# A change to a kernel

A Trainium2 kernel in raw Bass. Each change is traced through the code before it is run; then its result is given, and at the end why.

## The inputs

From the reference program:

~~~python
kernel_name = 'mk_adaln_d1_jaxref_r8_61d2ea'
~~~

The reference program's inputs, by name, type and shape:

~~~text
L0_attn_x: float32 [4, 512, 128]
L0_attn_Wd_q_w: float32 [128, 64]
L0_attn_Wd_q_b: float32 [64]
L0_attn_Wu_q_w: float32 [64, 128]
L0_attn_Wu_q_b: float32 [128]
L0_attn_Wq_r_w: float32 [64, 128]
L0_attn_Wq_r_b: float32 [128]
L0_attn_Wk_r_w: float32 [128, 128]
L0_attn_Wk_r_b: float32 [128]
L0_attn_Wd_kv_w: float32 [128, 64]
L0_attn_Wd_kv_b: float32 [64]
L0_attn_Wu_k_w: float32 [64, 128]
L0_attn_Wu_k_b: float32 [128]
L0_attn_Wu_v_w: float32 [64, 128]
L0_attn_Wu_v_b: float32 [128]
L0_attn_Wo_w: float32 [128, 128]
L0_attn_Wo_b: float32 [128]
L0_ffn_Wg: float32 [128, 8]
L0_ffn_W1: float32 [8, 128, 512]
L0_ffn_b1: float32 [8, 512]
L0_ffn_W2: float32 [8, 512, 128]
L0_ffn_b2: float32 [8, 128]
L0_c: float32 [4, 128]
L0_wmod: float32 [128, 768]
~~~

## The kernel

This version passes the check below. Parts that the changes do not touch are left out, as marked.

~~~python
import numpy as np
import concourse.bass as bass
from concourse import mybir
from contextlib import ExitStack
NB, L, D = 4, 512, 128
NT = NB * L
NH, HD = 16, 8
DC = 64
TC = L // 128
NS = NB * NH // 4
NE, FF, CAP = 8, 512, 2
TOP = NT * CAP // NE
FC = FF // 128
SC = TOP // 128
SCALE = 1.0 / 12.0
# ... lines 16 to 21 stand in the diff
EXACT = 10
EXP_BANKS = [(4, 5)[n] if n < 2 else (4, 5, 7)[(n + 1) % 3] for n in range(2 * 2 * TC)]
TURN_BANKS, LAST_TURN = (0, 2), 2
A_BANKS = (0, 3)
CHUNKS, SLOT_BANK = ((0, 2), (2, NE)), (2, 6)
M_GA, M_SB, M_CB, M_GB = range(4)
def build(nc, t, out):
# ... lines 29 to 32 left out
    ds = bass.ds
    qs_dram = nc.dram_tensor("q_parts", [NB, len(PART_Q), 2, HD, 8, L], bf16, kind="Internal").ap()
    ks_dram = nc.dram_tensor("k_parts", [NB, len(PART_Q), 2, HD, 8, L], bf16, kind="Internal").ap()
    rows_dram = nc.dram_tensor("rows", [NT, HW], fp32, kind="Internal").ap()
    ctx = ExitStack()
    with ctx:
        def sb(name, shape, dt=fp32):
            return ctx.enter_context(nc.sbuf_tensor(name, shape, dt))
        def sem(name):
            return ctx.enter_context(nc.semaphore(name))
# ... lines 43 to 50 stand in the diff
        cos_t = sb("cos_t", [D, L])
        sin_t = sb("sin_t", [D, L])
        wo = sb("wo", [D, D])
        wg = sb("wg", [D, NE])
        ident = sb("ident", [128, 128])
        se = sb("se", [D, 4, NB])
        modcol = sb("modcol", [D, 4, NB])
        modrow = sb("modrow", [128, NB, 4 * D])
        wo_g = sb("wo_g", [D, NB, D])
# ... lines 60 to 65 stand in the diff
        Vall = sb("Vall", [128, NB, 4, TC, 32])
        QB, KB = (sb(n, [128, 4, 2, L], bf16) for n in ("QB", "KB"))
# ... lines 68 to 70 left out
        big = sb("big", [128, 2 * 4 * TC * L])
        PT = big[:, :].rearrange("p (u j c q) -> p u j c q", u=2, j=4, c=TC)
        VA = sb("VA", [128, 2, TC, 4, 32])
# ... lines 74 to 76 left out
        def carve():
            at = [0]
            def view(*shape, dt=fp32):
                n = int(np.prod(shape)) * (4 if dt in (fp32, i32) else 2) // 4
                v = big[:, at[0]:at[0] + n]
                at[0] += n
                assert at[0] <= 2 * 4 * TC * L
                v = v if dt == fp32 else v.bitcast(dt)
                names = "abcd"[:len(shape)]
                return v.rearrange(f"p ({' '.join(names)}) -> p {' '.join(names)}", **dict(zip(names, shape)))
# ... lines 87 to 93 stand in the diff
        def flat(buf, letters):
            axes = " ".join(letters)
            return buf[:].rearrange(f"p {axes} -> p ({axes})")
        x2 = X
        aT = flat(QB, "abt")[:, 0:4 * L].bitcast(fp32).rearrange("p (u t) -> p u t", t=L)
        xn2 = flat(KB, "abt")[:, 0:4 * L].bitcast(fp32).rearrange("p (u c d) -> p u c d", u=2, c=TC)
# ... lines 100 to 102 left out
        sgn, mag = (rw_place[:, i * 2 * NB * D:(i + 1) * 2 * NB * D].rearrange("p (b j d) -> p b j d", b=NB, j=2)
# ... lines 104 to 108 left out
        view = carve()
# ... lines 110 to 123 left out
        view = carve()
# ... lines 125 to 129 left out
        iota32, tok16 = sb("iota32", [128, 32], fp16), sb("tok16", [128, NSEG], fp16)
        tok32, warm = sb("tok32", [128, NSEG]), sb("warm", [128, 1])
# ... lines 132 to 143 stand in the diff
        s_kad, s_kh, s_kr, s_km, s_kl = (sem(n) for n in ("s_kad", "s_kh", "s_kr", "s_km", "s_kl"))
        s_qh, s_qr, s_qm, s_ql = (sem(n) for n in ("s_qh", "s_qr", "s_qm", "s_ql"))
        w_k = [sem(f"w_k{u}") for u in range(2)]
        w_q = [sem(f"w_q{u}") for u in range(2)]
        s_one = sem("s_one")
        s_gate = sem("s_gate")
        l_g = [sem(f"l_g{r}") for r in range(4)]
        l_e = [sem(f"l_e{r}") for r in range(4)]
        s_mx, s_mxd, s_mt, s_mn, s_pp, s_parts = (
            sem(n) for n in ("s_mx", "s_mxd", "s_mt", "s_mn", "s_pp", "s_parts"))
        s_sc, s_ex, s_va, s_pv, s_oe, s_ot, s_rs, s_no = (
            sem(n) for n in ("s_sc", "s_ex", "s_va", "s_pv", "s_oe", "s_ot", "s_rs", "s_no"))
        s_prep, s_gp, s_xb = sem("s_prep"), sem("s_gp"), sem("s_xb")
        s_aT, s_aTe, s_y, s_x2 = (sem(n) for n in ("s_aT", "s_aTe", "s_y", "s_x2"))
        s_st2, s_v2, s_r2, s_xn2, s_xm2, s_h2 = (
            sem(n) for n in ("s_st2", "s_v2", "s_r2", "s_xn2", "s_xm2", "s_h2"))
        s_h2t, s_h2e, s_lg, s_gl, s_ge, s_g1, s_g = (
            sem(n) for n in ("s_h2t", "s_h2e", "s_lg", "s_gl", "s_ge", "s_g1", "s_g"))
        s_gr = sem("s_gr")
        w_out, w_row = sem("w_out"), sem("w_row")
        w_gb = sem("w_gb")
        l_top = sem("l_top")
        s_cnt, s_tot, s_cand, s_sig, s_sel, s_selp, s_tk = (
            sem(n) for n in ("s_cnt", "s_tot", "s_cand", "s_sig", "s_sel", "s_selp", "s_tk"))
        s_one_a, s_one_t = sem("s_one_a"), sem("s_one_t")
        s_tok = sem("s_tok")
        s_next, s_reach, s_found = sem("s_next"), sem("s_reach"), sem("s_found")
        s_one_ab, s_slot, s_idx, s_ones = sem("s_one_ab"), sem("s_slot"), sem("s_idx"), sem("s_ones")
        l_w1 = [sem(f"l_w1_{u}") for u in range(2)]
        l_w2 = [sem(f"l_w2_{u}") for u in range(2)]
        g_in = [sem(f"g_in{u}") for u in range(2)]
        w_sc = [sem(f"w_sc{u}") for u in range(2)]
        s_gt, s_gx, s_gg, s_up, s_gelu, s_dn, s_yb, s_yo = (
            sem(n) for n in ("s_gt", "s_gx", "s_gg", "s_up", "s_gelu", "s_dn", "s_yb", "s_yo"))
        block = ctx.enter_context(nc.Block())
        def max_bank(u, n):
            return 2 * ((u + n + (n >= TC)) % 2)
        @block.sync
# ... lines 182 to 215 stand in the diff
                        b = slice(q, q + 1) if isinstance(q, int) else ds(q, 1)
                        src = part[b, :, half, :, 2 * r:2 * r + 2, :]
                        rows = slice(64 * half, 64 * half + PR)
                        sp.dma_start(buf[rows, r], src.rearrange("o j d i t -> (o j) d (i t)")).then_inc(l_g[r], 16)
            def load_max(s, r):
                sp.wait_ge(s_parts, s + 1)
                for half in range(2):
                    for p in range(3):
                        at = 64 * half + PR + p
                        sp.dma_start(QB[at:at + 1, r].rearrange("p i q -> p (i q)"),
                                     mxp[8 * half:8 * half + 8, r % 2, p, :]).then_inc(l_e[r], 16)
            def step(q, r, more_group=True):
                s = q * 4 + r
                if more_group:
                    sp.wait_ge(s_sc, 16 * s)
                    load_group(q + (r + 3) // 4, (r + 3) % 4)
                load_max(s + 1, (r + 1) % 4)
            store_parts(0, 0)
            sp.wait_ge(s_one, 1)
# ... lines 235 to 242 stand in the diff
            load_max(0, 0)
            load_group(0, 3)
            for u in range(2):
                sp.wait_ge(w_k[u], 16 + 96)
                sp.wait_ge(w_q[u], 16 + 96)
            step(0, 0, more_group=False)
# ... lines 249 to 256 left out
            sp.wait_ge(s_gate, 2)
            for b in range(NB):
                sp.dma_start(
                    rows_dram[b * L:(b + 1) * L, D + NE:HW].rearrange("(c p) d -> p c d", p=128),
                    modrow[:, b:b + 1, M_GB * D:(M_GB + 1) * D].to_broadcast([128, TC, D])).then_inc(w_gb, 16)
            for b in range(NB):
                sp.wait_ge(s_x2, b + 1)
                sp.dma_start(out[b].rearrange("(c p) d -> p c d", p=128),
                             x2[:, b * TC:(b + 1) * TC, :]).then_inc(w_out, 16)
            sp.wait_ge(s_gr, NB)
            sp.wait_ge(s_h2, NB)
            sp.dma_start(rows_dram[:, 0:D + NE].rearrange("(n p) d -> p n d", p=128), rw[:]).then_inc(w_row, 16)
            def load_expert(e, u):
                if isinstance(e, int):
                    a, b = t["w1"][e], t["w2"][e]
                else:
                    a = t["w1"][ds(e, 1)].rearrange("o h f -> (o h) f")
                    b = t["w2"][ds(e, 1)].rearrange("o f h -> (o f) h")
                    sp.wait_ge(s_up, (e - 1) * FC)
                sp.dma_start(w1s[:, u, :], a).then_inc(l_w1[u], 16)
                if not isinstance(e, int):
                    sp.wait_ge(s_dn, (e - 1) * 2)
                sp.dma_start(w2s[:, u, :, :], b.rearrange("(c p) h -> p c h", p=128)).then_inc(l_w2[u], 16)
            load_expert(0, 0)
            load_expert(1, 1)
            with sp.Fori(1, NE // 2) as it:
                for u in range(2):
                    load_expert(it * 2 + u, u)
        @block.gpsimd
        def _(pool):
            for s_ in (s_kt, s_qt, s_kf, s_u, s_qad, s_qf):
                pool.sem_inc(s_, 1)
# ... lines 289 to 304 stand in the diff
            def parts_q(b, u, more=True):
                pool.wait_ge(s_qad, b + 2)
                pool.wait_ge(s_u, b + 2)
                nc.gpsimd.tensor_tensor(qf[:], qad[:], qu[:], ALU.add).then_inc(s_qf, 1)
                pool.wait_ge(s_qf, b + 2)
                pool.wait_ge(s_qh, b + 1)
                nc.gpsimd.tensor_tensor(qr[:], qf[:], qp[:, u, 0, :], ALU.subtract).then_inc(s_qr, 1)
                if more:
                    rotate_q(b + 1)
                pool.wait_ge(s_qm, b + 1)
                nc.gpsimd.tensor_tensor(qp[:, u, 2, :], qr[:], qp[:, u, 1, :], ALU.subtract).then_inc(s_ql, 1)
            rotate_q(0)
            with pool.Fori(0, NB // 2 - 1) as it:
                parts_q(it * 2, 0)
                parts_q(it * 2 + 1, 1)
            parts_q(NB - 2, 0)
            parts_q(NB - 1, 1, more=False)
            pool.wait_ge(s_prep, 2)
            def values(s, u):
# ... lines 324 to 333 stand in the diff
                pool.wait_ge(s_mn, s + 1)
                pool.sem_inc(s_held, 1)
                nc.gpsimd.tensor_copy(mxp[:, u, 0, :], mxn[:]).then_inc(s_pp, 1)
                pool.wait_ge(s_pp, 3 * s + 1)
                nc.gpsimd.tensor_tensor(mxr[:], mxn[:], mxp[:, u, 0, :], ALU.subtract).then_inc(s_pp, 1)
                pool.wait_ge(s_pp, 3 * s + 2)
                pool.sem_inc(s_held, 1)
                nc.gpsimd.tensor_copy(mxp[:, u, 1, :], mxr[:]).then_inc(s_pp, 1)
# ... lines 342 to 357 stand in the diff
                max_parts(it * 2 + 2, 0)
            values(14, 0)
            max_parts(15, 1)
            def rstd_2(b):
                t4 = slice(b * TC, (b + 1) * TC)
                pool.wait_ge(s_v2, b + 1)
                nc.gpsimd.tensor_tensor(rstd2[:, t4], var2[:, t4], mhalf[:, 0:TC], ALU.pow).then_inc(s_r2, 1)
            def rows_2(b):
                pool.wait_ge(s_xn2, b + 1)
                rows = rw[:, b * TC:(b + 1) * TC, 0:D]
                scale, shift = (modrow[:, b:b + 1, m * D:(m + 1) * D].to_broadcast([128, TC, D]) for m in (M_CB, M_SB))
                nc.gpsimd.tensor_tensor(rows, xn2[:, b % 2], scale, ALU.mult).then_inc(s_xm2, 1)
                pool.wait_ge(s_xm2, b + 1)
                nc.gpsimd.tensor_tensor(rows, rows, shift, ALU.add).then_inc(s_h2, 1)
# ... lines 372 to 394 left out
            def scatter(e):
                if e > 0:
                    pool.wait_ge(w_sc[(e - 1) % 2], (e - 1) // 2 * 64 + 64)
                for c in range(SC):
                    if c % (SC // 2) == 0:
                        pool.wait_ge(s_yo, 2 * e + c // (SC // 2) + 1)
                    pool.indirect_dma_start(
                        out=out_rows, out_offset=bass.IndirectOffsetOnAxis(ap=idx[:, e, c:c + 1], axis=0),
                        in_=ys[:, e % 2, c, :], in_offset=None, compute_op=ALU.add).then_inc(w_sc[e % 2], 16)
# ... lines 404 to 420 left out
        def _(act):
            act.wait_ge(l_c, 32)
# ... lines 423 to 463 stand in the diff
                    act.wait_ge(s_parts, s)
                nc.scalar.activation(mxn[:], ps[0:16, 7, 0:128], ACT.Copy).then_inc(s_mn, 1)
            def out_copy(s):
                act.wait_ge(s_pv, s + 1)
                if not (isinstance(s, int) and s == 0):
                    act.wait_ge(s_ot, s)
                nc.scalar.activation(osb[:], ps[:, 6, :], ACT.Copy).then_inc(s_oe, 1)
            def gates_out(b):
                act.wait_ge(s_gl, b + 1)
                cols = slice(b * TC * NE, (b + 1) * TC * NE)
                nc.scalar.activation(ge[:, cols], ps[:, 1, cols], ACT.Exp, scale=-1.0).then_inc(s_ge, 1)
            def step(s, u, prev=True, more_max=True, last=False):
                for n in range(16):
# ... lines 477 to 485 left out
                    if n == 0 and not (isinstance(s, int) and s < 2):
                        act.wait_ge(s_pv, s - 1)
                    act.wait_ge(s_sc, 16 * s + n + 1)
# ... lines 489 to 494 stand in the diff
            with act.Fori(1, NS // 2 - 1) as it:
                step(it * 2, 0)
                step(it * 2 + 1, 1)
            step(14, 0)
            step(15, 1, more_max=False, last=True)
# ... lines 500 to 502 left out
            nc.scalar.activation(tok32[:], tok16[:], ACT.Copy).then_inc(s_tok, 1)
            act.wait_ge(s_ones, 1)
            nc.scalar.activation(warm[:], ones[:, 0:1], ACT.Gelu)
            for n, (first, last) in enumerate(CHUNKS):
# ... lines 507 to 515 left out
                nc.scalar.activation(slots[0:16, cols], ps[0:16, SLOT_BANK[n], cols], ACT.Copy).then_inc(s_slot, 1)
            act.wait_ge(l_top, 16 * 8)
            def gelu(e, u):
                if not (isinstance(e, int) and e < 2):
                    act.wait_ge(s_dn, (e - 1) * 2)
                for f in range(FC):
                    act.wait_ge(s_up, e * FC + f + 1)
                    bias = b1c[:, e, f:f + 1] if isinstance(e, int) else b1c[:, ds(e, 1), f]
                    nc.scalar.activation(hid[:, u, f, :], ps[:, 1 + f, :], ACT.Gelu, bias=bias).then_inc(s_gelu, 1)
# ... lines 525 to 530 left out
        def _(dve):
            dve.wait_ge(s_silu, 1)
            nc.vector.tensor_scalar_add(se[:, 1, :], se[:, 0, :], 1.0).then_inc(s_silu, 1)
            dve.wait_ge(s_silu, 2)
            nc.vector.reciprocal(se[:, 2, :], se[:, 1, :]).then_inc(s_silu, 1)
            dve.wait_ge(s_silu, 3)
            nc.vector.tensor_tensor(se[:, 3, :], se[:, 2, :], cT[:], ALU.mult).then_inc(s_silu, 1)
            def moments(b):
                t4 = slice(b * TC, (b + 1) * TC)
                dve.wait_ge(l_x[b], 16)
                for n in range(b * TC, (b + 1) * TC):
                    ins = nc.vector.bn_stats(stat[:, n, :], X[:, n, :])
                ins.then_inc(s_stat, 1)
                dve.wait_ge(s_stat, 2 * b + 1)
                for n in range(b * TC, (b + 1) * TC):
# ... lines 546 to 558 stand in the diff
            nc.vector.tensor_copy(modcol[:, 0:4:2, :], cols[:, 0:4:2, :]).then_inc(s_modc, 1)
# ... lines 560 to 598 stand in the diff
                                               op0=ALU.add, op1=ALU.mult)
                nc.vector.scalar_tensor_tensor(out=kss[:], in0=ps[:, 3, :], scalar=bcol[:, 6:7], in1=sin_t[:],
                                               op0=ALU.add, op1=ALU.mult).then_inc(s_kt, 1)
            def parts_k(b, u, more=True):
                dve.wait_ge(s_kt, b + 2)
                nc.vector.tensor_tensor(kad[:], kcs[:], kss[:], ALU.add).then_inc(s_kad, 1)
                dve.wait_ge(s_kad, b + 1)
                dve.wait_ge(s_kc, b + 1)
                nc.vector.scalar_tensor_tensor(out=kf[:], in0=ps[:, 5, :], scalar=bcol[:, 4:5], in1=kad[:],
                                               op0=ALU.add, op1=ALU.add).then_inc(s_kf, 1)
                dve.wait_ge(s_qAB, b + 1)
# ... lines 610 to 612 left out
                nc.vector.scalar_tensor_tensor(out=qss[:], in0=ps[:, 7, :], scalar=bcol[:, 3:4], in1=sin_t[:],
                                               op0=ALU.add, op1=ALU.mult).then_inc(s_qt, 1)
# ... lines 615 to 617 left out
                dve.wait_ge(s_kh, b + 1)
                nc.vector.tensor_tensor(kr[:], kf[:], kp[:, u, 0, :], ALU.subtract).then_inc(s_kr, 1)
# ... lines 620 to 623 left out
                dve.wait_ge(s_km, b + 1)
                nc.vector.tensor_tensor(kp[:, u, 2, :], kr[:], kp[:, u, 1, :], ALU.subtract).then_inc(s_kl, 1)
            def normed(s, bank):
# ... lines 627 to 630 left out
                dst = (An[:, s // 4, :, s % 4, :] if isinstance(s, int) else
# ... lines 632 to 644 left out
            def step(s, u, prev=True, more_max=True):
# ... lines 646 to 650 left out
            def residual(b):
                t4 = range(b * TC, (b + 1) * TC)
# ... lines 653 to 833 left out
            def gated(e, u):
                b2v = b2r[:, e:e + 1, :] if isinstance(e, int) else b2r[:, ds(e, 1), :]
                for h in range(2):
                    tiles = slice(h * SC // 2, (h + 1) * SC // 2)
                    dve.wait_ge(s_dn, e * 2 + h + 1)
                    nc.vector.tensor_tensor(yb[:, u, tiles], ps[:, 5 + h, 0:TOP // 2].rearrange("p (c d) -> p c d", d=D),
                                            b2v.to_broadcast([128, SC // 2, D]), ALU.add).then_inc(s_yb, 1)
# ... lines 841 to 845 left out
                    nc.vector.tensor_tensor(ys[:, u, tiles], yb[:, u, tiles], gg[:, u, tiles],
                                            ALU.mult).then_inc(s_yo, 1)
# ... lines 848 to 860 left out
        def _(pe):
            mm = nc.tensor.matmul
            pe.wait_ge(s_silu, 4)
# ... lines 864 to 922 stand in the diff
                if n == 0:
                    pe.wait_ge(l_g[r], (q + 1) * 64)
                if n == TC + 1:
                    if not (isinstance(s, int) and s < 4):
                        pe.wait_ge(s_no, s - 3)
                elif not (isinstance(s, int) and 8 * s + n < 2):
# ... lines 929 to 934 left out
            def max_turn(s, u):
# ... lines 936 to 938 left out
                nc.tensor.transpose(ps[0:16, 7, 0:128], mx[:, u, :], ident[:]).then_inc(s_mt, 1)
            def exp_unit(q, r, n):
# ... lines 941 to 944 left out
                if n == 4:
                    pe.wait_ge(s_mn, min(s + 2, NS) if isinstance(s, int) else s + 2)
# ... lines 947 to 1019 left out
            def beside_14(n):
                for at, stage, b in ((0, turn_a, 0), (1, turn_a, 1), (2, project, 0), (3, turn_a, 2),
                                     (4, project, 1), (6, project, 2)):
                    if n == at:
                        stage(b)
# ... lines 1025 to 1031 stand in the diff
                    if n == 1 and turn:
                        max_turn(s + 1, 1 - u)
                    if n == 4 and prev2:
# ... lines 1035 to 1037 left out
                    exp_unit(q, r, 2 * n)
                    exp_unit(q, r, 2 * n + 1)
                    if prev:
# ... lines 1041 to 1056 stand in the diff
            step(0, 2)
            step(0, 3)
            with pe.Fori(1, NB - 1) as q:
                for r in range(4):
                    step(q, r)
            step(3, 0)
# ... lines 1063 to 1069 stand in the diff
                    out_turn(13, LAST_TURN)
                if n == 6:
# ... lines 1072 to 1090 left out
            nc.tensor.transpose(ps[:, 3, 0:128], g_en[:].rearrange("p e n -> p (e n)"), ident[:]).then_inc(s_lg, 1)
            pe.wait_ge(l_top, 16 * 8)
            with pe.Fori(0, ROUNDS // 5) as it:
                for v in range(5):
                    pe.wait_ge(s_cnt, it * 5 + v + 1)
# ... lines 1096 to 1136 left out
            def down(e, u):
                pe.wait_ge(s_gelu, e * FC + FC)
                pe.wait_ge(l_w2[u], (e // 2 + 1) * 16)
                for c in range(SC):
                    h, at = c // (SC // 2), c % (SC // 2)
# ... lines 1142 to 1172 left out
def kernel(**inputs):
# ... lines 1174 to 1176 left out
    order = np.array([(8 * half + h8) * HD + d for half in range(2) for d in range(HD) for h8 in range(8)])
    swapped = order ^ 1
    vorder = np.array([(8 * half + 2 * g + i) * HD + d
                       for g in range(4) for i in range(2) for half in range(2) for d in range(HD)])
    none = np.zeros((DC, D), np.float32)
    cos, sin = tables()
    part = np.arange(128)
    seg = part // (128 // NE)
    arrays = {
# ... lines 1186 to 1192 stand in the diff
        "bcol": np.stack([np.concatenate([a["Wd_q_b"], a["Wd_kv_b"]]), a["Wu_q_b"][order], a["Wq_r_b"][order],
                          a["Wq_r_b"][swapped], a["Wu_k_b"][order], a["Wk_r_b"][order], a["Wk_r_b"][swapped]], 1),
        "brow": np.stack([a["Wu_v_b"][vorder], a["Wo_b"]]),
        "cos": cos[order], "sin": sin[order],
        "wo": a["Wo_w"][vorder, :],
# ... lines 1198 to 1203 left out
        "scale_t": np.tile(2.0 ** (2 * np.arange(ROUNDS - 1, -1, -1)), (128, 1)).astype(np.float32),
        "cand_t": np.tile(np.append(np.array([1, 2, 3, 0]) * 4 ** np.arange(ROUNDS - 1, -1, -1)[:, None], [[0] * 4], 0),
                          (128, 1, 1)).astype(np.int32),
        "iota32": np.tile(np.arange(32), (128, 1)).astype(np.float16),
# ... lines 1208 to 1217 left out
~~~

## The check

Each version is built for the chip and then run in the instruction-level simulator with its race detector on. The run must end, and the outputs must be finite and agree with the reference within bounds. A version can fail by a data race, a semaphore race, a deadlock, NaN or inf, wrong values, a read of memory that it has not written, or a refusal by the build. The simulator fills memory that was never written with NaN and refuses most reads of bytes that still belong to an earlier tile.

## Change 1, to the kernel above

~~~diff
--- before.py
+++ after.py
@@ -16,6 +16,7 @@
 EPS = 1e-5
 PART_Q = [0, 0, 0, 1, 1, 2]
 PART_K = [1, 0, 2, 0, 1, 0]
+ONE_PAIR = float(np.uint32(0x3F803F80).view(np.float32))
 PR = 8 * len(PART_Q)
 HW = D + NE + D
 ROUNDS = 15
@@ -43,8 +44,10 @@
         X = sb("X", [128, NB * TC, D])
         cT = sb("cT", [D, NB])
         wmod = sb("wmod", [D, 6 * D])
-        w_x = sb("w_x", [D, 3 * D])
+        w_x = sb("w_x", [D, 2 * D])
         w_ct = sb("w_ct", [128, 5 * D])
+        wdT = sb("wdT", [128, D])
+        wc = sb("wc", [D, 5 * D])
         bcol = sb("bcol", [D, 7])
         bv_row = sb("bv_row", [128, D])
         bo_row = sb("bo_row", [128, D])
@@ -60,6 +63,7 @@
         bo_g = sb("bo_g", [128, NB, D])
         stat = sb("stat", [128, NB * TC, 6])
         mv = sb("mv", [128, NB * TC, 2])
+        negm, nmr = sb("negm", [128, NB * TC]), sb("nmr", [128, NB * TC])
         var = sb("var", [128, NB * TC])
         rstd = sb("rstd", [128, NB * TC])
         mhalf = sb("mhalf", [128, NB * TC])
@@ -87,7 +91,7 @@
             return view
         view = carve()
         xn = view(NB * TC, D)
-        hT, ct = view(NB, L), view(NB, L)
+        hT = view(NB, L)
         kcs, kss, kad, kf, kr = (view(L) for _ in range(5))
         qcs, qss, qad, qu, qf, qr = (view(L) for _ in range(6))
         kp, qp = view(2, 3, L, dt=bf16), view(2, 3, L, dt=bf16)
@@ -132,12 +136,13 @@
         ones = sb("ones", [128, 128])
         ps = ctx.enter_context(nc.psum_tensor("ps", [128, 8, 512], fp32))
         l_x = [sem(f"l_x{b}") for b in range(NB)]
-        l_id, l_w, l_tab, l_c = sem("l_id"), sem("l_w"), sem("l_tab"), sem("l_c")
+        l_id, l_w, l_wx, l_tab, l_o, l_c = (sem(n) for n in ("l_id", "l_w", "l_wx", "l_tab", "l_o", "l_c"))
         s_silu, s_mod, s_modc, s_modr = sem("s_silu"), sem("s_mod"), sem("s_modc"), sem("s_modr")
         s_stat, s_ln = sem("s_stat"), sem("s_ln")
         s_const = sem("s_const")
         s_rstd, s_xn = sem("s_rstd"), sem("s_xn")
-        s_T, s_hT, s_CT, s_ct, s_V, s_vd = (sem(n) for n in ("s_T", "s_hT", "s_CT", "s_ct", "s_V", "s_vd"))
+        s_T, s_hT, s_V, s_vd = (sem(n) for n in ("s_T", "s_hT", "s_V", "s_vd"))
+        s_nm, s_wc, s_wce, s_bias, s_bd = (sem(n) for n in ("s_nm", "s_wc", "s_wce", "s_bias", "s_bd"))
         s_held = sem("s_held")
         s_kt, s_qt, s_kf, s_u, s_qad, s_qf = (sem(n) for n in ("s_kt", "s_qt", "s_kf", "s_u", "s_qad", "s_qf"))
         s_kAB, s_qAB, s_qc, s_kc = (sem(n) for n in ("s_kAB", "s_qAB", "s_qc", "s_kc"))
@@ -182,34 +187,39 @@
         def _(sp):
             sp.dma_start(cT[:], t["cT"]).then_inc(l_c, 16)
             sp.dma_start(wmod[:], t["wmod"]).then_inc(l_c, 16)
-            sp.dma_start(ident[:], t["ident"]).then_inc(l_id, 16)
-            for b in range(NB):
+            def load_x(b):
                 sp.dma_start(X[:, b * TC:(b + 1) * TC, :],
                              t["x"][b].rearrange("(c p) d -> p c d", p=128)).then_inc(l_x[b], 16)
-                if b < 3:
-                    dst, src = ((w_x, "w_x"), (bcol, "bcol"), (w_ct, "w_ct"))[b]
-                    sp.dma_start(dst[:], t[src]).then_inc(l_w, 16)
+            load_x(0)
+            sp.dma_start(wdT[:], t["wdT"]).then_inc(l_w, 16)
+            sp.dma_start(w_ct[:], t["w_ct"]).then_inc(l_w, 16)
+            sp.dma_start(bcol[:], t["bcol"]).then_inc(l_w, 16)
+            load_x(1)
+            sp.dma_start(ident[:], t["ident"]).then_inc(l_id, 16)
+            sp.dma_start(w_x[:], t["w_x"]).then_inc(l_wx, 16)
+            load_x(2)
+            load_x(3)
             sp.dma_start(cos_t[:], t["cos"]).then_inc(l_tab, 16)
             sp.dma_start(sin_t[:], t["sin"]).then_inc(l_tab, 16)
             sp.dma_start(bv_row[:], t["brow"][0:1, :].to_broadcast([128, D])).then_inc(l_tab, 16)
-            sp.dma_start(bo_row[:], t["brow"][1:2, :].to_broadcast([128, D])).then_inc(l_tab, 16)
-            sp.dma_start(wo[:], t["wo"]).then_inc(l_tab, 16)
-            sp.dma_start(wg[:], t["wg"]).then_inc(l_tab, 16)
+            sp.dma_start(bo_row[:], t["brow"][1:2, :].to_broadcast([128, D])).then_inc(l_o, 16)
+            sp.dma_start(wo[:], t["wo"]).then_inc(l_o, 16)
+            sp.dma_start(wg[:], t["wg"]).then_inc(l_o, 16)
             for dst, src in ((b1c, "b1c"), (same_e, "same_e"), (lower, "lower"), (scale_t, "scale_t"), (cand_t, "cand_t"),
                              (iota32, "iota32"), (tok16, "tok16")):
                 sp.dma_start(dst[:], t[src]).then_inc(l_top, 16)
             sp.dma_start(b2r[:], t["b2"].unsqueeze(0).to_broadcast([128, NE, D])).then_inc(l_top, 16)
             def store_parts(b, u):
-                for buf, dram, order, done, w in ((kp, ks_dram, PART_K, s_kl, w_k),
-                                                  (qp, qs_dram, PART_Q, s_ql, w_q)):
+                for buf, dram, order, p, done, w in ((kp, ks_dram, PART_K, 0, s_kh, w_k), (kp, ks_dram, PART_K, 1, s_km, w_k),
+                                                     (qp, qs_dram, PART_Q, 0, s_qh, w_q), (kp, ks_dram, PART_K, 2, s_kl, w_k),
+                                                     (qp, qs_dram, PART_Q, 1, s_qm, w_q), (qp, qs_dram, PART_Q, 2, s_ql, w_q)):
                     sp.wait_ge(done, b + 1)
                     places = dram[b].rearrange("j a d h t -> (a d h) j t")
-                    for p in range(3):
-                        at = [j for j in range(len(order)) if order[j] == p]
-                        step = at[1] - at[0] if len(at) > 1 else 1
-                        sp.dma_start(
-                            places[:, at[0]:at[-1] + 1:step, :],
-                            buf[:, u, p, :].unsqueeze(1).to_broadcast([128, len(at), L])).then_inc(w[u], 16)
+                    at = [j for j in range(len(order)) if order[j] == p]
+                    step = at[1] - at[0] if len(at) > 1 else 1
+                    sp.dma_start(
+                        places[:, at[0]:at[-1] + 1:step, :],
+                        buf[:, u, p, :].unsqueeze(1).to_broadcast([128, len(at), L])).then_inc(w[u], 16)
             def load_group(q, r):
                 for buf, part in ((KB, ks_dram), (QB, qs_dram)):
                     for half in range(2):
@@ -235,8 +245,8 @@
             sp.wait_ge(w_k[0], 16 + 48)
             sp.wait_ge(w_q[0], 16 + 48)
             load_group(0, 0)
+            load_group(0, 1)
             store_parts(1, 1)
-            load_group(0, 1)
             store_parts(2, 0)
             load_group(0, 2)
             store_parts(3, 1)
@@ -289,16 +299,18 @@
             for s_ in (*w_k, *w_q):
                 pool.sem_inc(s_, 16)
             nc.gpsimd.memset(mhalf[:], -0.5).then_inc(s_const, 1)
+            nc.gpsimd.memset(KB[:].rearrange("p r i t -> p (r i t)").bitcast(fp32), ONE_PAIR).then_inc(s_one, 1)
+            nc.gpsimd.memset(VA[:], 0.0).then_inc(s_prep, 1)
+            pool.wait_ge(s_prep, 1)
+            nc.gpsimd.memset(VA[:, :, :, :, HD:HD + 1], 1.0).then_inc(s_prep, 1)
+            nc.gpsimd.memset(ones[:], 1.0).then_inc(s_ones, 1)
             pool.wait_ge(s_const, 1)
             for b in range(NB):
                 t4 = slice(b * TC, (b + 1) * TC)
                 pool.wait_ge(s_ln, b + 1)
                 nc.gpsimd.tensor_tensor(rstd[:, t4], var[:, t4], mhalf[:, t4], ALU.pow).then_inc(s_rstd, 1)
-            nc.gpsimd.memset(KB[:], 1.0).then_inc(s_one, 1)
-            nc.gpsimd.memset(VA[:], 0.0).then_inc(s_prep, 1)
-            pool.wait_ge(s_prep, 1)
-            nc.gpsimd.memset(VA[:, :, :, :, HD:HD + 1], 1.0).then_inc(s_prep, 1)
-            nc.gpsimd.memset(ones[:], 1.0).then_inc(s_ones, 1)
+                pool.wait_ge(s_rstd, b + 1)
+                nc.gpsimd.tensor_tensor(nmr[:, t4], negm[:, t4], rstd[:, t4], ALU.mult).then_inc(s_nm, 1)
             def rotate_q(b):
                 pool.wait_ge(s_qt, b + 2)
                 nc.gpsimd.tensor_tensor(qad[:], qcs[:], qss[:], ALU.add).then_inc(s_qad, 1)
@@ -324,10 +336,16 @@
                 if not (isinstance(s, int) and s < 2):
                     pool.wait_ge(s_pv, s - 1)
                 pool.sem_inc(s_held, 1)
-                src = (Vall[:, s // 4, s % 4] if isinstance(s, int)
-                       else Vall[:, ds(s // 4, 1), ds(s % 4, 1)].rearrange("p a b c d -> p (a b c) d"))
-                nc.gpsimd.tensor_copy(VA[:, u, :, :, 0:HD],
-                                      src.rearrange("p c (j d) -> p c j d", d=HD)).then_inc(s_va, 1)
+                g4 = bv_row[:].rearrange("p (g w) -> p g w", g=4)
+                if isinstance(s, int):
+                    pool.wait_ge(s_vd, s // 4 + 1)
+                    src, bias = Vall[:, s // 4, s % 4], g4[:, s % 4:s % 4 + 1]
+                else:
+                    src = Vall[:, ds(s // 4, 1), ds(s % 4, 1)].rearrange("p a b c d -> p (a b c) d")
+                    bias = g4[:, ds(s % 4, 1)]
+                nc.gpsimd.tensor_tensor(VA[:, u, :, :, 0:HD], src.rearrange("p c (j d) -> p c j d", d=HD),
+                                        bias.rearrange("p o (j d) -> p o j d", d=HD).to_broadcast([128, TC, 4, HD]),
+                                        ALU.add).then_inc(s_va, 1)
             def max_parts(s, u):
                 if not (isinstance(s, int) and s < 2):
                     pool.wait_ge(s_sc, 16 * (s - 2) + 1)
@@ -342,16 +360,51 @@
                 pool.wait_ge(s_pp, 3 * s + 3)
                 nc.gpsimd.tensor_tensor(mxp[:, u, 2, :], mxr[:], mxp[:, u, 1, :],
                                         ALU.subtract).then_inc(s_parts, 1)
+            gate_rows = modrow[:, :, :].rearrange("p b (j c) -> p b j c", c=D)[:, :, 0:4:3, :]
+            ga, cb = (modrow[:, :, m * D:(m + 1) * D] for m in (M_GA, M_CB))
+            def gates_size(n):
+                b2 = slice(2 * n, 2 * n + 2)
+                v, sgn_n, mag_n = gate_rows[:, b2], sgn[:, b2], mag[:, b2]
+                pool.wait_ge(s_modr, 2 * n + 2)
+                nc.gpsimd.tensor_scalar(sgn_n, v, 0.0, 0.5, ALU.is_ge, ALU.subtract).then_inc(s_gp, 1)
+                pool.wait_ge(s_gp, 4 * n + 1)
+                nc.gpsimd.tensor_tensor(mag_n, v, sgn_n, ALU.mult).then_inc(s_gp, 1)
+            def gates_bound(n):
+                b2 = slice(2 * n, 2 * n + 2)
+                v, sgn_n, mag_n = gate_rows[:, b2], sgn[:, b2], mag[:, b2]
+                pool.wait_ge(s_gp, 4 * n + 2)
+                nc.gpsimd.tensor_scalar(mag_n, mag_n, 0.125, 4.0, ALU.max, ALU.mult).then_inc(s_gp, 1)
+                pool.wait_ge(s_gp, 4 * n + 3)
+                nc.gpsimd.tensor_tensor(v, mag_n, sgn_n, ALU.mult).then_inc(s_gp, 1)
+            def gates_use(n):
+                b2 = slice(2 * n, 2 * n + 2)
+                nc.gpsimd.tensor_scalar(cb[:, b2], cb[:, b2], 1.0, None, ALU.add)
+                pool.wait_ge(s_gp, 4 * n + 4)
+                pool.wait_ge(l_o, 48)
+                nc.gpsimd.tensor_tensor(wo_g[:, b2], ga[:, b2], wo[:].unsqueeze(1).to_broadcast([D, 2, D]), ALU.mult)
+                nc.gpsimd.tensor_tensor(bo_g[:, b2], ga[:, b2], bo_row[:].unsqueeze(1).to_broadcast([128, 2, D]),
+                                        ALU.mult).then_inc(s_gate, 1)
+            pool.wait_ge(s_bd, 1)
             max_parts(0, 0)
             values(0, 0)
             max_parts(1, 1)
+            gates_size(0)
+            gates_bound(0)
             values(1, 1)
             max_parts(2, 0)
+            gates_use(0)
+            gates_size(1)
+            values(2, 0)
+            max_parts(3, 1)
+            gates_bound(1)
+            gates_use(1)
+            values(3, 1)
+            max_parts(4, 0)
             pool.wait_ge(s_gate, 2)
             xv = X[:, :, :].rearrange("p (b c) d -> p b c d", b=NB)
             nc.gpsimd.tensor_tensor(xv, xv, bo_g[:].unsqueeze(2).to_broadcast([128, NB, TC, D]),
                                     ALU.add).then_inc(s_xb, 1)
-            with pool.Fori(1, NS // 2 - 1) as it:
+            with pool.Fori(2, NS // 2 - 1) as it:
                 values(it * 2, 0)
                 max_parts(it * 2 + 1, 1)
                 values(it * 2 + 1, 1)
@@ -423,41 +476,63 @@
             nc.scalar.activation(se[:, 0, :], cT[:], ACT.Exp, scale=-1.0).then_inc(s_silu, 1)
             def modrow_out(b):
                 act.wait_ge(s_mod, b + 2)
-                nc.scalar.activation(modrow[:, b, :], ps[:, 2 + b % 2, :], ACT.Copy).then_inc(s_modr, 1)
-            modrow_out(0)
-            modrow_out(1)
-            act.wait_ge(s_modc, 2)
+                nc.scalar.activation(modrow[:, b, :], ps[:, (1, 6, 6, 6)[b], :], ACT.Copy).then_inc(s_modr, 1)
+            def normed_1(b):
+                act.wait_ge(s_nm, b + 1)
+                for n in range(b * TC, (b + 1) * TC):
+                    ins = nc.scalar.activation(xn[:, n, :], X[:, n, :], ACT.Identity, bias=nmr[:, n:n + 1],
+                                               scale=rstd[:, n:n + 1])
+                ins.then_inc(s_xn, 1)
             def h_out(b):
                 act.wait_ge(s_T, b + 1)
-                nc.scalar.activation(hT[:, b, :], ps[:, 6 + b % 2, :], ACT.Identity,
+                nc.scalar.activation(hT[:, b, :], ps[:, b % 2, :], ACT.Identity,
                                      bias=modcol[:, 0, b:b + 1], scale=modcol[:, 1, b:b + 1]).then_inc(s_hT, 1)
-            def ct_out(b):
-                act.wait_ge(s_CT, b + 1)
-                nc.scalar.activation(ct[:, b, :], ps[:, b % 2, :], ACT.Identity, bias=bcol[:, 0:1]).then_inc(s_ct, 1)
+            def values_out(b):
+                act.wait_ge(s_V, b + 1)
+                nc.scalar.activation(Vall[:, b], ps[:, 4 + b % 2, :].rearrange("p (c g d) -> p g c d", c=TC, g=4),
+                                     ACT.Copy).then_inc(s_vd, 1)
+            def key_high(b, u):
+                act.wait_ge(s_kf, b + 2)
+                act.wait_ge(w_k[u], b // 2 * 48 + 16)
+                nc.scalar.activation(kp[:, u, 0, :], kf[:], ACT.Copy).then_inc(s_kh, 1)
+            def query_straight(b):
+                act.wait_ge(s_qc, b + 1)
+                act.wait_ge(s_qf, b + 1)
+                nc.scalar.activation(qu[:], ps[:, 4, :], ACT.Identity, bias=bcol[:, 1:2]).then_inc(s_u, 1)
+            def key_mid(b, u):
+                act.wait_ge(s_kr, b + 1)
+                nc.scalar.activation(kp[:, u, 1, :], kr[:], ACT.Copy).then_inc(s_km, 1)
+            def query_high(b, u):
+                act.wait_ge(s_qf, b + 2)
+                act.wait_ge(w_q[u], b // 2 * 48 + 16)
+                nc.scalar.activation(qp[:, u, 0, :], qf[:], ACT.Copy).then_inc(s_qh, 1)
+            def query_mid(b, u):
+                act.wait_ge(s_qr, b + 1)
+                nc.scalar.activation(qp[:, u, 1, :], qr[:], ACT.Copy).then_inc(s_qm, 1)
+            act.wait_ge(s_wc, 1)
+            nc.scalar.activation(wc[:, 0:512], ps[:, 6, :], ACT.Copy)
+            nc.scalar.activation(wc[:, 512:640], ps[:, 7, 0:128], ACT.Copy).then_inc(s_wce, 1)
+            act.wait_ge(s_modc, 2)
+            normed_1(0)
             h_out(0)
-            act.wait_ge(l_w, 48)
+            modrow_out(0)
             for b in range(1, NB):
+                normed_1(b)
                 h_out(b)
-                ct_out(b - 1)
-                if b >= 2:
-                    modrow_out(b)
-            ct_out(NB - 1)
-            with act.Fori(0, NB // 2) as it:
-                for u in range(2):
-                    b = it * 2 + u
-                    act.wait_ge(s_kf, b + 2)
-                    act.wait_ge(w_k[u], it * 48 + 16)
-                    nc.scalar.activation(kp[:, u, 0, :], kf[:], ACT.Copy).then_inc(s_kh, 1)
-                    act.wait_ge(s_qc, b + 1)
-                    act.wait_ge(s_qf, b + 1)
-                    nc.scalar.activation(qu[:], ps[:, 4, :], ACT.Identity, bias=bcol[:, 1:2]).then_inc(s_u, 1)
-                    act.wait_ge(s_kr, b + 1)
-                    nc.scalar.activation(kp[:, u, 1, :], kr[:], ACT.Copy).then_inc(s_km, 1)
-                    act.wait_ge(s_qf, b + 2)
-                    act.wait_ge(w_q[u], it * 48 + 16)
-                    nc.scalar.activation(qp[:, u, 0, :], qf[:], ACT.Copy).then_inc(s_qh, 1)
-                    act.wait_ge(s_qr, b + 1)
-                    nc.scalar.activation(qp[:, u, 1, :], qr[:], ACT.Copy).then_inc(s_qm, 1)
+            act.wait_ge(s_bd, 1)
+            for b in range(NB):
+                u = b % 2
+                key_high(b, u)
+                query_straight(b)
+                if b:
+                    query_mid(b - 1, 1 - u)
+                key_mid(b, u)
+                query_high(b, u)
+            query_mid(NB - 1, 1)
+            modrow_out(1)
+            values_out(0)
+            values_out(1)
+            modrow_out(2)
             def max_out(s):
                 act.wait_ge(s_mt, s + 1)
                 if not (isinstance(s, int) and s == 0):
@@ -489,6 +564,9 @@
                     nc.scalar.activation(PT[:, u, 2 * i + half, kc, :], ps[:, EXP_BANKS[n], :], ACT.Exp,
                                          scale=SCALE).then_inc(s_ex, 1)
             max_out(0)
+            values_out(2)
+            values_out(3)
+            modrow_out(3)
             max_out(1)
             step(0, 0, prev=False, more_max=False)
             step(1, 1, prev=False)
@@ -546,13 +624,8 @@
                     ins = nc.vector.bn_aggr(mv[:, n, :], stat[:, n, :])
                 ins.then_inc(s_stat, 1)
                 dve.wait_ge(s_stat, 2 * b + 2)
+                nc.vector.tensor_scalar(negm[:, t4], mv[:, t4, 0], -1.0, None, ALU.mult)
                 nc.vector.tensor_scalar_add(var[:, t4], mv[:, t4, 1], EPS).then_inc(s_ln, 1)
-            def norm(b):
-                dve.wait_ge(s_rstd, b + 1)
-                for n in range(b * TC, (b + 1) * TC):
-                    ins = nc.vector.tensor_scalar(xn[:, n, :], X[:, n, :], mv[:, n, 0:1], rstd[:, n:n + 1],
-                                                  ALU.subtract, ALU.mult)
-                ins.then_inc(s_xn, 1)
             moments(0)
             dve.wait_ge(s_mod, 1)
             cols = ps[:, 4, 0:4 * NB].rearrange("p (j b) -> p j b", b=NB)
@@ -560,39 +633,12 @@
             nc.vector.tensor_scalar_add(modcol[:, 1:4:2, :], cols[:, 1:4:2, :], 1.0).then_inc(s_modc, 1)
             for b in range(1, NB):
                 moments(b)
-                norm(b - 1)
-            norm(NB - 1)
-            gate_rows = modrow[:, :, :].rearrange("p b (j c) -> p b j c", c=D)[:, :, 0:4:3, :]
-            ga, cb = (modrow[:, :, m * D:(m + 1) * D] for m in (M_GA, M_CB))
-            def gates_prep(n):
-                b2 = slice(2 * n, 2 * n + 2)
-                v, sgn_n, mag_n = gate_rows[:, b2], sgn[:, b2], mag[:, b2]
-                dve.wait_ge(s_modr, 2 * n + 2)
-                nc.vector.tensor_scalar(sgn_n, v, 0.0, 0.5, ALU.is_ge, ALU.subtract).then_inc(s_gp, 1)
-                dve.wait_ge(s_gp, 4 * n + 1)
-                nc.vector.tensor_tensor(mag_n, v, sgn_n, ALU.mult).then_inc(s_gp, 1)
-                dve.wait_ge(s_gp, 4 * n + 2)
-                nc.vector.scalar_tensor_tensor(out=mag_n, in0=mag_n, scalar=0.125, in1=sgn_n, op0=ALU.max,
-                                               op1=ALU.mult).then_inc(s_gp, 1)
-                nc.vector.tensor_scalar(cb[:, b2], cb[:, b2], 1.0, None, ALU.add)
-                dve.wait_ge(s_gp, 4 * n + 3)
-                nc.vector.tensor_scalar(v, mag_n, 4.0, None, ALU.mult).then_inc(s_gp, 1)
-                dve.wait_ge(s_gp, 4 * n + 4)
-                nc.vector.tensor_tensor(wo_g[:, b2], ga[:, b2], wo[:].unsqueeze(1).to_broadcast([D, 2, D]), ALU.mult)
-                nc.vector.tensor_tensor(bo_g[:, b2], ga[:, b2], bo_row[:].unsqueeze(1).to_broadcast([128, 2, D]),
-                                        ALU.mult).then_inc(s_gate, 1)
-            def values_out(b):
-                dve.wait_ge(s_V, b + 1)
-                nc.vector.tensor_tensor(
-                    Vall[:, b], ps[:, 4 + b % 2, :].rearrange("p (c g d) -> p g c d", c=TC, g=4),
-                    bv_row[:].rearrange("p (g d) -> p g d", g=4).unsqueeze(2).to_broadcast([128, 4, TC, 32]),
-                    ALU.add).then_inc(s_vd, 1)
-            dve.wait_ge(l_tab, 96)
-            gates_prep(0)
-            for b in range(NB):
-                values_out(b)
-            gates_prep(1)
+            dve.wait_ge(s_bias, 1)
             dve.wait_ge(l_w, 48)
+            dve.wait_ge(l_tab, 48)
+            nc.vector.tensor_tensor(bcol[:, 1:5], bcol[:, 1:5], ps[:, 5, 0:4], ALU.add)
+            nc.vector.tensor_tensor(bv_row[:], bv_row[:], ps[:, 5, 128:256], ALU.add).then_inc(s_bd, 1)
+            dve.wait_ge(s_bd, 1)
             def rotate_k(b):
                 dve.wait_ge(s_kAB, b + 1)
                 nc.vector.scalar_tensor_tensor(out=kcs[:], in0=ps[:, 2, :], scalar=bcol[:, 5:6], in1=cos_t[:],
@@ -864,59 +910,67 @@
             for j, m in enumerate((0, 1, 3, 4)):
                 ins = mm(ps[:, 4, j * NB:(j + 1) * NB], wmod[:, m * D:(m + 1) * D], se[:, 3, :], start=True, stop=True)
             ins.then_inc(s_mod, 1)
-            def modrows(b):
-                if b >= 2:
-                    pe.wait_ge(s_modr, b - 1)
-                mm(ps[:, 2 + b % 2, :], se[:, 3, b:b + 1].to_broadcast([D, 128]), wmod[:, 2 * D:6 * D],
+            pe.wait_ge(l_w, 48)
+            mm(ps[:, 6, :], wdT[:], w_ct[:, 0:512], start=True, stop=True)
+            mm(ps[:, 7, 0:D], wdT[:], w_ct[:, 512:640], start=True, stop=True).then_inc(s_wc, 1)
+            for j in range(4):
+                mm(ps[:, 5, j:j + 1], w_ct[:, j * D:(j + 1) * D], bcol[:, 0:1], start=True, stop=True)
+            mm(ps[:, 5, 128:256], bcol[:, 0:1].to_broadcast([128, 128]), w_ct[:, 4 * D:5 * D],
+               start=True, stop=True).then_inc(s_bias, 1)
+            def modrows(b, bank):
+                mm(ps[:, bank, :], se[:, 3, b:b + 1].to_broadcast([D, 128]), wmod[:, 2 * D:6 * D],
                    start=True, stop=True).then_inc(s_mod, 1)
-            modrows(0)
-            modrows(1)
+            def turn_x(b):
+                pe.wait_ge(s_xn, b + 1)
+                if b == 2:
+                    pe.wait_ge(s_hT, 1)
+                if b == 1:
+                    pe.wait_ge(s_modr, 1)
+                if b == 3:
+                    pe.wait_ge(s_hT, 2)
+                for c in range(TC):
+                    ins = nc.tensor.transpose(ps[:, b % 2, c * 128:(c + 1) * 128], xn[:, b * TC + c, :], ident[:])
+                ins.then_inc(s_T, 1)
+            def project_k(b):
+                pe.wait_ge(s_hT, b + 1)
+                pe.wait_ge(s_kt, b + 1)
+                mm(ps[:, 2, :], w_x[:, 0:D], hT[:, b, :], start=True, stop=True)
+                mm(ps[:, 3, :], w_x[:, D:2 * D], hT[:, b, :], start=True, stop=True).then_inc(s_kAB, 1)
+            def project_rest(b):
+                pe.wait_ge(s_kf, b + 1)
+                mm(ps[:, 5, :], wc[:, 3 * D:4 * D], hT[:, b, :], start=True, stop=True).then_inc(s_kc, 1)
+                pe.wait_ge(s_qt, b + 1)
+                mm(ps[:, 6, :], wc[:, D:2 * D], hT[:, b, :], start=True, stop=True)
+                mm(ps[:, 7, :], wc[:, 2 * D:3 * D], hT[:, b, :], start=True, stop=True).then_inc(s_qAB, 1)
+                pe.wait_ge(s_u, b + 1)
+                mm(ps[:, 4, :], wc[:, 0:D], hT[:, b, :], start=True, stop=True).then_inc(s_qc, 1)
+            def project_v(b):
+                if b < 2:
+                    pe.wait_ge((s_u, s_kf)[b], NB + 1)
+                else:
+                    pe.wait_ge(s_vd, b - 1)
+                for c in range(TC):
+                    ins = mm(ps[:, 4 + b % 2, c * 128:(c + 1) * 128], hT[:, b, c * 128:(c + 1) * 128],
+                             wc[:, 4 * D:5 * D], start=True, stop=True)
+                ins.then_inc(s_V, 1)
             pe.wait_ge(l_id, 16)
+            turn_x(0)
+            modrows(0, 1)
+            pe.wait_ge(l_wx, 16)
+            project_k(0)
+            turn_x(1)
+            pe.wait_ge(s_wce, 1)
             pe.wait_ge(s_modc, 2)
-            for n in range(NB + 2):
-                if n < NB:
-                    b = n
-                    pe.wait_ge(s_xn, b + 1)
-                    if b >= 2:
-                        pe.wait_ge(s_hT, b - 1)
-                    for c in range(TC):
-                        ins = nc.tensor.transpose(ps[:, 6 + b % 2, c * 128:(c + 1) * 128], xn[:, b * TC + c, :],
-                                                  ident[:])
-                    ins.then_inc(s_T, 1)
-                if 1 <= n <= NB:
-                    b = n - 1
-                    pe.wait_ge(s_hT, b + 1)
-                    if b == 0:
-                        pe.wait_ge(l_w, 48)
-                    if b >= 2:
-                        pe.wait_ge(s_ct, b - 1)
-                    mm(ps[:, b % 2, :], w_x[:, 0:D], hT[:, b, :], start=True, stop=True).then_inc(s_CT, 1)
-                if n >= 2:
-                    b = n - 2
-                    pe.wait_ge(s_ct, b + 1)
-                    if b >= 2:
-                        pe.wait_ge(s_vd, b - 1)
-                    for c in range(TC):
-                        ins = mm(ps[:, 4 + b % 2, c * 128:(c + 1) * 128], ct[64:128, b, c * 128:(c + 1) * 128],
-                                 w_ct[64:128, 4 * D:5 * D], start=True, stop=True)
-                    ins.then_inc(s_V, 1)
-                if 2 <= n < NB:
-                    modrows(n)
-            pe.wait_ge(s_modr, NB)
-            with pe.Fori(0, NB) as b:
-                h_b = hT[:, ds(b, 1), :].rearrange("p o t -> p (o t)")
-                c_b = ct[:, ds(b, 1), :].rearrange("p o t -> p (o t)")
-                pe.wait_ge(s_kt, b + 1)
-                mm(ps[:, 2, :], w_x[:, D:2 * D], h_b, start=True, stop=True)
-                mm(ps[:, 3, :], w_x[:, 2 * D:3 * D], h_b, start=True, stop=True).then_inc(s_kAB, 1)
-                pe.wait_ge(s_vd, NB)
-                pe.wait_ge(s_kf, b + 1)
-                mm(ps[:, 5, :], w_ct[:, 3 * D:4 * D], c_b, start=True, stop=True).then_inc(s_kc, 1)
-                pe.wait_ge(s_qt, b + 1)
-                mm(ps[:, 6, :], w_ct[:, D:2 * D], c_b, start=True, stop=True)
-                mm(ps[:, 7, :], w_ct[:, 2 * D:3 * D], c_b, start=True, stop=True).then_inc(s_qAB, 1)
-                pe.wait_ge(s_u, b + 1)
-                mm(ps[:, 4, :], w_ct[:, 0:D], c_b, start=True, stop=True).then_inc(s_qc, 1)
+            pe.wait_ge(s_bd, 1)
+            project_rest(0)
+            turn_x(2)
+            project_k(1)
+            turn_x(3)
+            project_rest(1)
+            project_k(2)
+            project_rest(2)
+            project_k(3)
+            project_rest(3)
             def max_unit(q, r, n):
                 s, u = q * 4 + r, r % 2
                 i, qc = n // 4, n % 4
@@ -1025,7 +1079,7 @@
             warm_x = ones[:].bitcast(bf16)
             def stay_warm(n):
                 for _ in range(n):
-                    mm(ps[:, 6, 0:256], warm_x[:, 0:128], warm_x, start=True, stop=True)
+                    mm(ps[:, 7, 256:512], warm_x[:, 0:128], warm_x, start=True, stop=True)
             def step(q, r, prev=True, prev2=True, more_max=True, turn=True, beside=None):
                 s, u = q * 4 + r, r % 2
                 for n in range(8):
@@ -1041,16 +1095,38 @@
                         weigh(s - 1, 1 - u, n // 2, slice(n % 2 * (L // 2), (n % 2 + 1) * (L // 2)))
                     if beside is not None:
                         beside(n)
-            pe.wait_ge(s_kt, NB + 1)
+            pe.wait_ge(s_hT, NB)
             for n in range(8):
+                if n == 1:
+                    pe.wait_ge(s_kt, NB + 1)
                 max_unit(0, 0, n)
+                if n == 2:
+                    pe.wait_ge(s_qt, NB + 1)
+                    modrows(1, 6)
+                if n == 4:
+                    project_v(0)
+                if n == 6:
+                    project_v(1)
+                if n == 7:
+                    pe.wait_ge(s_modr, 2)
+                    modrows(2, 6)
             for done in (s_kf, s_u, s_qt):
                 pe.wait_ge(done, NB + 1)
             max_turn(0, 0)
             pe.wait_ge(s_ones, 1)
             for n in range(8):
                 max_unit(0, 1, n)
-                stay_warm(4)
+                if n == 1:
+                    project_v(2)
+                elif n == 3:
+                    project_v(3)
+                elif n == 5:
+                    pe.wait_ge(s_modr, 3)
+                    modrows(3, 6)
+                else:
+                    stay_warm(2)
+            pe.wait_ge(s_vd, NB)
+            pe.wait_ge(s_modr, NB)
             max_turn(1, 1)
             step(0, 0, prev=False, prev2=False, turn=False, beside=lambda n: stay_warm(4))
             step(0, 1, prev2=False)
@@ -1063,7 +1139,7 @@
             step(3, 1)
             pe.wait_ge(s_mxd, 8 * NS)
             pe.wait_ge(s_gate, 2)
-            pe.wait_ge(l_tab, 96)
+            pe.wait_ge(l_o, 48)
             step(3, 2, more_max=False, beside=beside_14)
             for n in range(8):
                 if n == 4:
@@ -1186,7 +1262,8 @@
         "x": a["x"],
         "cT": a["c"].T,
         "wmod": a["wmod"],
-        "w_x": np.concatenate([a["Wd_q_w"], a["Wd_kv_w"], a["Wk_r_w"][:, order], a["Wk_r_w"][:, swapped]], 1),
+        "wdT": np.concatenate([a["Wd_q_w"].T, a["Wd_kv_w"].T], 0),
+        "w_x": np.concatenate([a["Wk_r_w"][:, order], a["Wk_r_w"][:, swapped]], 1),
         "w_ct": np.concatenate([
             np.concatenate([a["Wu_q_w"][:, order], a["Wq_r_w"][:, order], a["Wq_r_w"][:, swapped], none, none], 1),
             np.concatenate([none, none, none, a["Wu_k_w"][:, order], a["Wu_v_w"][:, vorder]], 1)], 0),
~~~

### Trace

1. The diff in order.
- ONE_PAIR constant added. w_x shrinks; wdT, wc, negm and nmr are new. ct leaves the carve of big.
- Semaphores: l_wx, l_o, s_nm, s_wc, s_wce, s_bias and s_bd come in; s_CT and s_ct go.
- sync: load order, l_tab split, store_parts interleaved by part, load_group(0,1) earlier.
- gpsimd: memsets earlier, nmr added, values adds bv_row, gate work moves here from Vector, the Fori starts at 2.
- scalar: normed_1, values_out, wc copies, loop unrolled, modrow banks (1, 6, 6, 6).
- vector: negm, bias folding; norm, gates and values_out go.
- PE: wc and bias products, turn_x and project_*, V and mod rows inside the max units, stay_warm from bank 6 to `ps[:, 7, 256:512]`.
- host: wdT, w_x.

2. Is the folded weight right? `mm(ps[:, 6, :], wdT[:], w_ct[:, 0:512])` gives Wd times Wu over 128 rows, with the zero blocks of w_ct separating the q and kv halves. The bias columns j = 0..3 match bcol 1:5, and the broadcast product matches bv_row. Algebra closes.

3. Are banks 4 to 7 free for project_rest(0)? Bank 4 is read before s_modc 2. Bank 5 is read before s_bd 1. Banks 6 and 7 are read before s_wce 1. PE waits on all three. Closed.

4. Banks 0 and 1 in turn_x: turn_x(0) uses bank 0, and modrows(0, 1) and then turn_x(1) use bank 1 behind `pe.wait_ge(s_modr, 1)`. turn_x(2) waits s_hT 1 and turn_x(3) waits s_hT 2. Each wait covers the preceding reader of its bank.

5. Does the new order deadlock? turn_x(3) sits behind project_k(1), which needs s_kt 2. rotate_k(0) supplies that from project_k(0) and s_bd. ACT's h_out(3) then gets s_T 4. In the unrolled loop, query_mid(0) follows query_straight(1), which needs s_qc 2 and s_qf 2. parts_q(0) gives s_qf 2 and PE gives s_qc 2 after s_u 2, both before anything needs s_qm 1. rotate_q(1) also stands before that wait. No cycle in the printed part.

6. Stores: w_k[0] starts at 16 and store_parts(0,0) adds 48. key_high(2) waits 1*48+16 = 64, and the next increments need s_kh 3.

7. Carve shift by 2048 words: kcs now 4096, qcs 6656, qad 7680 to 8192, kp 9728, qp 11264 to 12800. PT u=0 is 0..8191 and u=1 is 8192..16383. qad now lies under u=0. The exps of s=0 need the max parts, which gpsimd makes after its last parts_q. kp and qp stay in u=1, whose exps need load_max(1), issued after the waits for 16+96. These close. Where rw_place (sgn, mag) lies is left out, so nothing is concluded about it.

8. V and mod rows beside max units: modrows(1, 6) follows s_qt 5. project_v(0) follows s_u 5 and project_v(1) follows s_kf 5. modrows(2, 6) follows s_modr 2. project_v(2) and (3) wait s_vd 1 and 2. modrows(3, 6) waits s_modr 3. ACT drains in the same order, with max_out(0) between. Closed.

9. stay_warm's new place: `mm(ps[:, 7, 256:512], warm_x[:, 0:128], warm_x, start=True, stop=True)`. Who else uses bank 7? First, max_turn writes `ps[0:16, 7, 0:128]` and increments s_mt, and ACT's max_out reads it under s_mt. After max_turn(0, 0), PE runs max_unit(0, 1, 0) and then stay_warm(2). The printed lines put no s_mn wait before it. ACT can be reading bank 7 in partitions 0..15 while PE writes columns 256:512 of the same bank over all quadrants. The bytes are disjoint, yet the Trainium skill's PSUM page says any two engines on one bank and quadrant at once collide, at disjoint columns too.

10. Second, the exp scores. EXP_BANKS for n = 0, 1 is 4, 5; beyond that it is (4, 5, 7)[(n + 1) % 3]. n = 2 gives 4, n = 3 gives 5, n = 4 gives 7, n = 5 gives 4, n = 6 gives 5, n = 7 gives 7. Bank 7 recurs at n = 10 and 13. ACT reads `ps[:, EXP_BANKS[n], :]`, all 512 columns, after `act.wait_ge(s_sc, 16 * s + n + 1)`.

11. `step(0, 0, prev=False, prev2=False, turn=False, beside=lambda n: stay_warm(4))` is unchanged, and beside(n) runs after exp_unit(2n) and exp_unit(2n+1). At loop trip n = 2, unit 4 fills bank 7, unit 5 fills bank 4, and then four warm matmuls write bank 7, columns 256:512. Does a wait stand between? stay_warm has none. exp_unit(5) needs at most bank 4 freed, that is unit 2 exponentiated, which says nothing of unit 4. ACT's read of unit 4 needs only s_sc 5 and is unordered against the warm writes. The same meeting occurs on trip 3 (unit 7), trip 5 (unit 10) and trip 6 (unit 13).

12. Would the old target have met this? Bank 6 is not in EXP_BANKS, and with prev=False in step (0, 0) no weigh writes it. The move creates the overlap. The data in half the columns would also become 128 (128 products of 1 by 1) where the warm write lands first.

13. Forecast: the early phase looks ordered. Possible first is the bank 7 meeting of stay_warm with max_out(0). Structurally certain is the unordered PE write against ACT's read of the same bytes in step (0, 0). Wrong exponentials would follow, but the unordered access is met first by the race detector. A data race is expected.

Verdict before the run: it fails with a data race (chance of passing: 4 in 100).

### Result

The version failed with a data race.

~~~text
PsumBankConflict: PSUM bank conflict (core 0): Activation READ(ps) and the earlier PE WRITE(ps) both use PSUM bank 7, partitions 0-31, and nothing orders them: the earlier instruction is PE instruction #83 and engine Activation is only synchronized with PE instructions through #79.
Prior Instruction I-2447 :  PE Matmult out=[dt.float32@ps_set+3840:[[4096, 128], [1, 256]]] in=[dt.bfloat16@ones_set:[[256, 128], [1, 256]], dt.bfloat16@ones_set:[[256, 128], [1, 128]]] start_tensor_calc=True stop_tensor_calc=True tile_size=(128, 128) tile_position=(0, 0) 
Current Instruction I-1061 : ACT Activation wait:S[s_mt]>=1 out=[dt.float32@mxn_set:[[128, 16], [1, 128]]] in=[dt.float32@ps_set+3584:[[4096, 16], [1, 128]], 0, 1, 0] func=ActivationFunctionType.Copy  update:S[s_mn]++1
  Fil
~~~

## Trying a fix

Step 9 of the trace found this fault. Activation I-1061 is `max_out(0)`, reading bank 7 on `s_mt>=1`; PE Matmult I-2447 (#83) is a `stay_warm` product, beyond the #79 that Activation knows. Step 11's overlap needs its own cure.

~~~diff
--- before.py
+++ after.py
@@ -1078,7 +1078,7 @@
                         stage(b)
             warm_x = ones[:].bitcast(bf16)
-            def stay_warm(n):
+            def stay_warm(n, place=ps[:, 6, 0:256]):
                 for _ in range(n):
-                    mm(ps[:, 7, 256:512], warm_x[:, 0:128], warm_x, start=True, stop=True)
+                    mm(place, warm_x[:, 0:128], warm_x, start=True, stop=True)
             def step(q, r, prev=True, prev2=True, more_max=True, turn=True, beside=None):
                 s, u = q * 4 + r, r % 2
@@ -1125,5 +1125,7 @@
                     modrows(3, 6)
                 else:
-                    stay_warm(2)
+                    if n == 0:
+                        pe.wait_ge(s_mn, 1)
+                    stay_warm(2, ps[:, 7, 256:512])
             pe.wait_ge(s_vd, NB)
             pe.wait_ge(s_modr, NB)
~~~

In the second max loop bank 7 is warmed only after `max_out(0)` has read it, and `max_turn(1, 1)` follows on PE. Step (0, 0) returns to bank 6, behind `pe.wait_ge(s_modr, NB)`. The new wait closes no cycle: everything Activation needs before `max_out(0)` is already issued. The remaining risk is a second fault that the first hid, for example where `rw_place` holds `sgn` and `mag` while Pool works on the gates. Chance of passing: 82 in 100.

The patched version passed the check.

The pass confirms the two hunks together; neither was run alone, and the patched version was not run on a chip. The patch cures the fault: `pe.wait_ge(s_mn, 1)` orders the first warm products, and the later ones in that loop, after the read. PE gives up running `max_unit(0, 1, 1)` and later units beside `max_out(0)`. Outside that loop the move to bank 7 is undone, since the default is bank 6.

## Why change 1 failed

The Trainium skill's PSUM page keeps engines apart by bank and 32-partition quadrant, whatever the columns. Before the change the warm products went to bank 6, which `max_out` does not read, and its earlier readers were already behind PE's waits. A chip can be harmed too: the page measures `PSUM_COLLISION` and wrong read data when a TensorE write overlaps a ScalarE read. Whether the two overlap in time is not run.

The trace in hindsight. The forecast of a data race was right, and step 9 found the reported pair. Step 13's "the early phase looks ordered" is false if that phase takes in the second max loop, where the reported conflict lies. The step names that conflict only as possible, and calls certain the meeting in `step(0, 0)`, which no run reported.

Step 12 is false in "half the columns would also become 128 (128 products of 1 by 1)". `ones[:].bitcast(bf16)` splits each fp32 1.0 into 0 and 1, so 128 appears only at odd partition and odd column, and the rest of the 256 columns becomes 0.

Step 11's second fault, bank 7 in `step(0, 0)`, recounts well (units 4, 7, 10, 13) but rests partly on left-out lines of `exp_unit`. The patched version lacks it, since its warm products there go to bank 6, which is not in `EXP_BANKS`. Step 7 leaves `rw_place` open on unprinted lines; the patched version passed with it unchanged.

To carry over. When a dummy or filler matmul is moved to another PSUM bank or added to another loop, list every other engine's reads and writes of that bank, in the quadrants that the matmul writes, in the same window, and find the wait that orders each one; disjoint columns do not separate them.
